# Merging the value projection and paired state corrections in the decoder's scan phase, with new PSUM banks and a start-state copy on ScalarE

A Trainium2 kernel in raw Bass, reviewed for correctness before it was run.

## The reference

~~~python
import numpy as np
import jax
import jax.numpy as jnp
def _softmax(x, axis=-1):
    return jax.nn.softmax(x, axis=axis)
def _gelu(x):
    return jax.nn.gelu(x, approximate=True)
def _silu(x):
    return jax.nn.silu(x)
def _sigmoid(x):
    return jax.nn.sigmoid(x)
def _layernorm(x, axis=-1, eps=1e-05):
    m = jnp.mean(x, axis=axis, keepdims=True)
    v = jnp.var(x, axis=axis, keepdims=True)
    return (x - m) / jnp.sqrt(v + eps)
def _scatter_add(tgt, idx, src, axis=0):
    return tgt.at[idx].add(src)
def _segment_sum(src, seg, n):
    return jax.ops.segment_sum(src, seg, n)
kernel_name = 'mk_decoder_postln_d1_seqx_r4_52bafe'
def setup_inputs(seed: int=0):
    np.random.seed(seed)
    _w = jnp.asarray
    def _rec_inputs():
        import jax
        import jax.numpy as jnp
        _rk = jax.random.key(seed)
        x = -0.0002928 + 1 * jax.random.normal(jax.random.fold_in(_rk, 1), (2, 1024, 256), jnp.float32)
        _lenS = 1024 - jax.random.randint(jax.random.fold_in(_rk, 7), (2,), 0, max(1, 1024 // 4) + 1, jnp.int32)
        _lenS2 = 64 - jax.random.randint(jax.random.fold_in(_rk, 8), (2,), 0, max(1, 64 // 4) + 1, jnp.int32)
        _ctx_1024P = jax.random.normal(jax.random.fold_in(_rk, 11), (2, 16, 256), jnp.float32)
        _ctx_1024c = jax.random.dirichlet(jax.random.fold_in(_rk, 511), 0.3 * jnp.ones((16,), jnp.float32), (2, 64))
        _ctx_1024t = jnp.einsum('bsk,bkd->bsd', _ctx_1024c, _ctx_1024P)
        _ctx_1024t = _ctx_1024t * jax.lax.rsqrt(jnp.mean(jnp.square(_ctx_1024t)) + 1e-12) * 0.953939
        ctx_1024 = 4.13588e-05 + 0.999923 * (_ctx_1024t + 0.3 * jax.random.normal(jax.random.fold_in(_rk, 611), (2, 64, 256), jnp.float32))
        return (x, ctx_1024)
    x, ctx_1024 = _rec_inputs()
    def _L0_attn_setup():
        import jax, jax.numpy as jnp
        import numpy as np
        B, T, D_MODEL, D_STATE = (8, 512, 256, 64)
        key = jax.random.key(seed)
        ks = jax.random.split(key, 10)
        def lecun(k, shape):
            fan_in = shape[0]
            return jax.random.normal(k, shape, dtype=jnp.float32) / jnp.sqrt(jnp.float32(fan_in))
        return {'x': jax.random.normal(ks[0], (B, T, D_MODEL), dtype=jnp.float32), 'W_in': lecun(ks[1], (D_MODEL, D_STATE)), 'b_in': jnp.zeros((D_STATE,), dtype=jnp.float32), 'W_gate': lecun(ks[2], (D_MODEL, D_MODEL)), 'b_gate': jnp.zeros((D_MODEL,), dtype=jnp.float32), 'W_out': lecun(ks[3], (D_MODEL, D_MODEL)), 'b_out': jnp.zeros((D_MODEL,), dtype=jnp.float32), 'A': lecun(ks[4], (D_STATE, D_STATE)) * 0.1, 'Bm': lecun(ks[5], (D_STATE, D_STATE)), 'C': lecun(ks[6], (D_MODEL, D_STATE)), 'D': lecun(ks[7], (D_MODEL, D_STATE))}
    _L0_attn_all = _L0_attn_setup()
    _L0_attn_in = {k: v for k, v in _L0_attn_all.items() if k in ('W_in', 'b_in', 'W_gate', 'b_gate', 'W_out', 'b_out', 'A', 'Bm', 'C', 'D')}
    del _L0_attn_all
    def _L0_xattn_setup():
        import jax, jax.numpy as jnp
        import numpy as np
        import math
        EMBED_DIM = 256
        NUM_HEADS = 16
        D_K = EMBED_DIM // NUM_HEADS
        B, S_DEC, S_ENC = (4, 256, 512)
        key = jax.random.key(seed)
        ks = jax.random.split(key, 12)
        s = 1.0 / math.sqrt(EMBED_DIM)
        return {'Q_decoder': jax.random.normal(ks[0], (B, S_DEC, EMBED_DIM), jnp.float32), 'K_encoder': jax.random.normal(ks[1], (B, S_ENC, EMBED_DIM), jnp.float32), 'V_encoder': jax.random.normal(ks[2], (B, S_ENC, EMBED_DIM), jnp.float32), 'Wq': jax.random.normal(ks[3], (EMBED_DIM, EMBED_DIM), jnp.float32) * s, 'bq': jnp.zeros((EMBED_DIM,), jnp.float32), 'Wk': jax.random.normal(ks[4], (EMBED_DIM, EMBED_DIM), jnp.float32) * s, 'bk': jnp.zeros((EMBED_DIM,), jnp.float32), 'Wv': jax.random.normal(ks[5], (EMBED_DIM, EMBED_DIM), jnp.float32) * s, 'bv': jnp.zeros((EMBED_DIM,), jnp.float32), 'Wo': jax.random.normal(ks[6], (EMBED_DIM, EMBED_DIM), jnp.float32) * s, 'bo': jnp.zeros((EMBED_DIM,), jnp.float32)}
    _L0_xattn_all = _L0_xattn_setup()
    _L0_xattn_in = {k: v for k, v in _L0_xattn_all.items() if k in ('Wq', 'bq', 'Wk', 'bk', 'Wv', 'bv', 'Wo', 'bo')}
    del _L0_xattn_all
    def _L0_ffn_setup():
        import jax, jax.numpy as jnp
        import numpy as np
        B, S, H = (4, 512, 256)
        E = 8
        GS = 2
        NG = E // GS
        F = int(H * 4 * (2.0 / 3.0))
        key = jax.random.key(seed)
        ks = jax.random.split(key, 7)
        sc_h = 1.0 / np.sqrt(H)
        sc_f = 1.0 / np.sqrt(F)
        return {'x': jax.random.normal(ks[0], (B, S, H), dtype=jnp.float32), 'Wr': jax.random.normal(ks[1], (H, E), dtype=jnp.float32) * sc_h, 'br': jnp.zeros((E,), dtype=jnp.float32), 'W_up': jax.random.normal(ks[2], (NG, H, F), dtype=jnp.float32) * sc_h, 'b_up': jax.random.normal(ks[3], (NG, F), dtype=jnp.float32) * 0.01, 'W_down': jax.random.normal(ks[4], (E, F, H), dtype=jnp.float32) * sc_f, 'b_down': jax.random.normal(ks[5], (E, H), dtype=jnp.float32) * 0.01}
    _L0_ffn_all = _L0_ffn_setup()
    _L0_ffn_in = {k: v for k, v in _L0_ffn_all.items() if k in ('Wr', 'br', 'W_up', 'b_up', 'W_down', 'b_down')}
    del _L0_ffn_all
    return {'x': x, 'ctx_1024': ctx_1024, 'L0_attn_W_in': _L0_attn_in['W_in'], 'L0_attn_b_in': _L0_attn_in['b_in'], 'L0_attn_W_gate': _L0_attn_in['W_gate'], 'L0_attn_b_gate': _L0_attn_in['b_gate'], 'L0_attn_W_out': _L0_attn_in['W_out'], 'L0_attn_b_out': _L0_attn_in['b_out'], 'L0_attn_A': _L0_attn_in['A'], 'L0_attn_Bm': _L0_attn_in['Bm'], 'L0_attn_C': _L0_attn_in['C'], 'L0_attn_D': _L0_attn_in['D'], 'L0_xattn_Wq': _L0_xattn_in['Wq'], 'L0_xattn_bq': _L0_xattn_in['bq'], 'L0_xattn_Wk': _L0_xattn_in['Wk'], 'L0_xattn_bk': _L0_xattn_in['bk'], 'L0_xattn_Wv': _L0_xattn_in['Wv'], 'L0_xattn_bv': _L0_xattn_in['bv'], 'L0_xattn_Wo': _L0_xattn_in['Wo'], 'L0_xattn_bo': _L0_xattn_in['bo'], 'L0_ffn_Wr': _L0_ffn_in['Wr'], 'L0_ffn_br': _L0_ffn_in['br'], 'L0_ffn_W_up': _L0_ffn_in['W_up'], 'L0_ffn_b_up': _L0_ffn_in['b_up'], 'L0_ffn_W_down': _L0_ffn_in['W_down'], 'L0_ffn_b_down': _L0_ffn_in['b_down']}
def reference(x, ctx_1024, L0_attn_W_in, L0_attn_b_in, L0_attn_W_gate, L0_attn_b_gate, L0_attn_W_out, L0_attn_b_out, L0_attn_A, L0_attn_Bm, L0_attn_C, L0_attn_D, L0_xattn_Wq, L0_xattn_bq, L0_xattn_Wk, L0_xattn_bk, L0_xattn_Wv, L0_xattn_bv, L0_xattn_Wo, L0_xattn_bo, L0_ffn_Wr, L0_ffn_br, L0_ffn_W_up, L0_ffn_b_up, L0_ffn_W_down, L0_ffn_b_down):
    import jax
    import jax.numpy as jnp
    def _L0_attn_ref(x, W_in, b_in, W_gate, b_gate, W_out, b_out, A, Bm, C, D):
        import jax, jax.numpy as jnp
        import numpy as np
        B, T, D_MODEL, D_STATE = (8, 512, 256, 64)
        u = x @ W_in + b_in
        gate = jax.nn.sigmoid(x @ W_gate + b_gate)
        u_t_first = jnp.swapaxes(u, 0, 1)
        h0 = jnp.zeros((x.shape[0], A.shape[0]), dtype=x.dtype)
        def step(h, u_t):
            h = h @ A + u_t @ Bm
            return (h, h)
        _, hs = jax.lax.scan(step, h0, u_t_first)
        hs = jnp.swapaxes(hs, 0, 1)
        y = jnp.einsum('btn,dn->btd', hs, C) + jnp.einsum('btn,dn->btd', u, D)
        y = y * gate
        return y @ W_out + b_out
    def _L0_xattn_ref(Q_decoder, K_encoder, V_encoder, Wq, bq, Wk, bk, Wv, bv, Wo, bo):
        import jax, jax.numpy as jnp
        import numpy as np
        import math
        EMBED_DIM = 256
        NUM_HEADS = 16
        D_K = EMBED_DIM // NUM_HEADS
        B, S_DEC, S_ENC = (4, 256, 512)
        b, sd, d = Q_decoder.shape
        se = K_encoder.shape[1]
        Q = (Q_decoder @ Wq + bq).reshape(b, sd, NUM_HEADS, D_K).transpose(0, 2, 1, 3)
        K = (K_encoder @ Wk + bk).reshape(b, se, NUM_HEADS, D_K).transpose(0, 2, 1, 3)
        V = (V_encoder @ Wv + bv).reshape(b, se, NUM_HEADS, D_K).transpose(0, 2, 1, 3)
        scores = jnp.einsum('bhqd,bhkd->bhqk', Q, K) / math.sqrt(D_K)
        attn = jax.nn.softmax(scores, axis=-1)
        out = jnp.einsum('bhqk,bhkd->bhqd', attn, V)
        out = out.transpose(0, 2, 1, 3).reshape(b, sd, d)
        return out @ Wo + bo
    def _L0_ffn_ref(x, Wr, br, W_up, b_up, W_down, b_down):
        import jax, jax.numpy as jnp
        import numpy as np
        B, S, H = (4, 512, 256)
        E = 8
        GS = 2
        NG = E // GS
        F = int(H * 4 * (2.0 / 3.0))
        b, s, h = x.shape
        n_tok = b * s
        k = n_tok // E
        xf = x.reshape(n_tok, h)
        logits = xf @ Wr + br
        Sm = jax.nn.softmax(logits, axis=-1)
        G_t, idx_t = jax.lax.top_k(Sm.T, k)
        G = G_t.T
        idx = idx_t.T
        tokens = xf[idx]
        group = jnp.arange(E) // GS
        Wu = W_up[group]
        bu = b_up[group]
        mid = jax.nn.silu(jnp.einsum('keh,ehf->kef', tokens, Wu) + bu)
        out = jnp.einsum('kef,efh->keh', mid, W_down) + b_down
        y = jnp.zeros_like(xf).at[idx].add(G[..., None] * out)
        return y.reshape(b, s, h)
    x = _layernorm(x + _L0_attn_ref(x, L0_attn_W_in, L0_attn_b_in, L0_attn_W_gate, L0_attn_b_gate, L0_attn_W_out, L0_attn_b_out, L0_attn_A, L0_attn_Bm, L0_attn_C, L0_attn_D), axis=-1)
    x = _layernorm(x + _L0_xattn_ref(x, ctx_1024, ctx_1024, L0_xattn_Wq, L0_xattn_bq, L0_xattn_Wk, L0_xattn_bk, L0_xattn_Wv, L0_xattn_bv, L0_xattn_Wo, L0_xattn_bo), axis=-1)
    x = _layernorm(x + _L0_ffn_ref(x, L0_ffn_Wr, L0_ffn_br, L0_ffn_W_up, L0_ffn_b_up, L0_ffn_W_down, L0_ffn_b_down), axis=-1)
    return x
_drawn_inputs = setup_inputs
def setup_inputs(seed=0):
    import zlib
    import numpy as np
    out = dict(_drawn_inputs(seed))
    spreads = {'L0_attn_b_in': (0.0, 0.1),
     'L0_attn_b_gate': (0.0, 0.378),
     'L0_attn_b_out': (0.0, 0.1),
     'L0_xattn_bq': (0.0, 0.1),
     'L0_xattn_bk': (0.0, 2.0),
     'L0_xattn_bv': (0.0, 0.1),
     'L0_xattn_bo': (0.0, 0.1),
     'L0_ffn_br': (0.0, 0.1)}
    factors = {'L0_ffn_b_up': 25.417, 'L0_ffn_b_down': 8.0}
    for name, (base, spread) in spreads.items():
        noise = np.random.default_rng([zlib.crc32(name.encode()), seed]).standard_normal(out[name].shape)
        drawn = base * np.exp(spread * noise) if base else spread * noise
        out[name] = jnp.asarray(drawn.astype(out[name].dtype))
    for name, factor in factors.items():
        out[name] = (out[name] * factor).astype(out[name].dtype)
    return out
~~~

## The kernel before

This version passed the check below.

Parts that the change does not touch are left out, as marked.

~~~python
from contextlib import ExitStack
import concourse.bass as bass
from concourse import mybir
def decoder_block(
    nc, x, ctx, w_in, b_in, w_gate, b_gate, w_out, b_out, a_mat, b_mat, c_mat, d_mat,
    wq, bq, wk, bk, wv, bv, wo, bo, wr, br, w_up, b_up, w_down, b_down, out,
):
    F32, F32R, BF16 = mybir.dt.float32, mybir.dt.float32r, mybir.dt.bfloat16
    F16 = mybir.dt.float16
    I32, U32 = mybir.dt.int32, mybir.dt.uint32
    I16 = mybir.dt.int16
    ALU, ACT, AX = mybir.AluOpType, mybir.ActivationFunctionType, mybir.AxisListType
    B, T, D = x.shape
    P = 128
    KC = D // P
    TOK = B * T
    L = 8
    CH = T // L
    NT = TOK // P
    NB = 4
    BLK = TOK // NB
    TPB = BLK // P
    NS = w_in.shape[1]
    SE = ctx.shape[1]
    DK = 16
    HD = D // DK
    PR = HD // 2
    E = wr.shape[1]
    TOP = TOK // E
    NG = w_up.shape[0]
    GS = E // NG
    F = w_up.shape[2]
    FC = -(-F // P)
    FP = FC * P
    FR = F - (FC - 1) * P
    assert 3 * FR + 2 == P
    RW = D + E
    EPS = 1e-5
    SCALE = DK ** -0.5
    ROUNDS = 15
    HIGH_ROUNDS = 7
    STEP = [2.0 ** (28 - 2 * r) for r in range(ROUNDS)]
    UNIT = [2.0 ** 16 if r < HIGH_ROUNDS else 1.0 for r in range(ROUNDS)]
    KQ = 3 * 32
    FAR = 4096
    PAIR = 2
    PAIRS = E // PAIR
    PR_ROWS = 16 * PAIR
    LAG = {"z1": -5, "mx": 2, "nmt": 6, "sc": 7, "pv": 11, "att": 12, "z2": 13, "x2t": 14, "lg": 15}
    LOW_BY_DVE = 2
    EARLY_ROWS = 3
    LAST_THIRD = (8, 10, 12)
    SECOND_LATER = 2
    SECOND_LAST = 4
    CENTRE_UNIT = -4
    RAW_UNIT = NT + LAG["sc"]
    UNITS = range(LAG["z1"], NT + LAG["lg"] + 1)
    LEVELS = [1 << k for k in range(7)]
    SOFTMAX_AT = (slice(0, NT - TPB), slice(NT - TPB, NT))
    es = ExitStack()
    with es:
        def dram(name, shape):
            return nc.dram_tensor(name, shape, F32, kind="Internal").ap()
# ... lines 64 to 127 left out
        LGT = place("LGT", [P, P], F32)
# ... lines 129 to 136 left out
        X = place("X", [P, NT, RW], F32)
# ... lines 138 to 140 left out
        XH = place("XH", [P, NB, KC, BLK], F32R)
        XL = place("XL", [P, NB, KC, BLK], F32R)
        QH = place("QH", [P, 2, KC, BLK], F32R, offset_of["XH"])
        QL = place("QL", [P, 2, KC, BLK], F32R, offset_of["XL"])
        HU = place("HU", [P, TOK], F32)
        NMT = place("NMT", [P, 2, BLK], F32R, offset_of["HU"])
# ... lines 147 to 151 left out
        G = place("G", [P, NB, KC, BLK], F32)
        QS = place("QS", [P, 2, PR, BLK], F32R)
        PT0 = place("PT0", [P, PR, BLK], F32)
        PT = [PT0, PT1]
        WIN = [place(n, [P, KC, P], F32R) for n in ("WINH", "WINL")]
        WG = [place(n, [P, KC, D], F32R) for n in ("WGH", "WGL")]
        WOUT = place("WOUT", [P, KC, D], F32)
        WQ = place("WQ", [P, KC, D], F32)
        WO = [place(n, [P, KC, D], F32R) for n in ("WOH", "WOL")]
        W1 = place("W1", [P, D], F32)
        KS = place("KS", [P, PR, B, P], F32R)
        KM = place("KM", [P, B, KC, HD // KC, SE], F32R)
        VB = place("VB", [P, B, PR, 2, DK + 1], F32)
        ATT = place("ATT", [P, TPB, D], F32)
        ATH = place("ATH", [P, 2, KC, P], F32R)
        ATL = place("ATL", [P, 2, KC, P], F32R)
        PW = place("PW", [NS, L + 1, NS], F32, offset_of["ATT"])
        PB = place("PB", [NS, 6, NS], F32, end_of["PW"])
        TW = place("TW", [NS, 9, NS], F32)
        HS = place("HS", [NS, B, CH + 1], F32)
        NMF = place("NMF", [P, TPB, HD], F32)
        NMS = place("NMS", [P, 2, TPB, PR, 2, 2], F32R)
        REC = place("REC", [P, 2, HD], F32)
        SEL = place("SEL", [32, PR, P], F32R)
# ... lines 176 to 181 left out
        stage = [offset_of["QS"]]
        def staged(name, shape, dt=F32):
            t = place(name, shape, dt, stage[0])
            stage[0] = end_of[name]
            assert stage[0] <= end_of["PT0"]
            return t
        win_s = staged("win_s", [P, KC, P])
        wg_s = staged("wg_s", [P, KC, D])
        wo_s = staged("wo_s", [P, KC, D])
        wk_s = staged("wk_s", [P, KC, D])
        wv_s = staged("wv_s", [P, KC, D])
        ab2_s = staged("ab2_s", [P, P])
        ab_s = ab2_s[:, 0:NS]
        zb_s = staged("zb_s", [P, P])
        mx_s = staged("mx_s", [P, P])
        cd_s = staged("cd_s", [P, KC, P])
        cdt_s = staged("cdt_s", [P, D])
        ctx_s = staged("ctx_s", [P, D])
        ctd_s = staged("ctd_s", [P, KC, B, 2, SE])
        kt_s = staged("kt_s", [P, KC, B * SE])
        kf_s = staged("kf_s", [P, KC, B, 2, SE])
        kh_s = staged("kh_s", [P, KC, B, 2, SE], F32R)
        kl_s = staged("kl_s", [P, KC, B, 2, SE], F32R)
        sel_s = staged("sel_s", [32, PR, 2, SE])
        top[0] = PHASE3
        idx = place("idx", [P, NT], I32)
        WUR = place("WUR", [P, 2, KC, FP], F32)
        WDR = place("WDR", [P, 2, FC, D], F32)
        XG = place("XG", [P, NT, RW], F32)
        assert end_of["WDR"] <= offset_of["X1_2"]
        FTH = place("FTH", [P, 4, KC, TOP], F32R, offset_of["X"])
        FTL = place("FTL", [P, 4, KC, TOP], F32R, end_of["FTH"])
        ML = place("ML", [P, 4, FC, TOP], F32R)
        MH = place("MH", [P, 4, FC, TOP], F32R)
        OHH = place("OHH", [P, PAIRS, NT, 16, PAIR], F16, offset_of["MH"] + 2 * FC * TOP * 4)
        OHL = place("OHL", [P, PAIRS, NT, 16, PAIR], F16, end_of["OHH"])
        OHT = place("OHT", [P, PAIRS, NT, 16, PAIR], F16, end_of["OHL"])
        token_b = place("token_b", [P, NT, PR_ROWS], F16, offset_of["MH"] + FC * TOP * 4)
        assert end_of["OHT"] <= end_of["MH"]
        WUH = place("WUH", [P, 2, KC, FP], F32R)
        WUL = place("WUL", [P, 2, KC, FP], F32R)
        WDH = place("WDH", [P, 3, FC, D], F32R)
        WDL = place("WDL", [P, 3, FC, D], F32R)
        OUT = place("OUT", [P, 4, D], F32)
        Y = place("Y", [P, NT, D], F32)
        ROWS = [place("ROWS0", [P, TOK], F32R, offset_of["WUR"]), place("ROWS1", [P, TOK], F32R)]
        row_id = place("row_id", [P, TOK], I32, offset_of["Y"])
        own_row = place("own_row", [P, 2], F32)
        OUTH = place("OUTH", [P, 2, D], F32R, end_of["ROWS0"])
        OUTL = place("OUTL", [P, 2, D], F32R, end_of["OUTH"])
        BY_PE = 4
        assert end_of["OUTL"] <= end_of["WUR"]
        LAST_GROUPS = ((0, 4), (4, 4), (8, 4), (12, 2), (14, 2))
        LAST_BY_ACT = 3
        top[0] = offset_of["ML"]
        bits = place("bits", [P, 2, P], I32)
        HV = place("HV", [P, P], F32)
        LV = place("LV", [P, P], F32)
# ... lines 240 to 260 left out
        bank = [es.enter_context(nc.psum_tensor(f"bank{k}", [P, 512], F32)) for k in range(8)]
# ... lines 262 to 265 left out
        def sem(name):
            return es.enter_context(nc.semaphore(name))
# ... lines 268 to 288 left out
        POWERS = [1 << k for k in range(9)]
# ... lines 290 to 303 left out
        CARRY_GATES = {0: [(0, 0)], 1: [(0, 1)], 4: [(1, 0)], 5: [(1, 1)], 6: [(2, 0)]}
        TABLES_AT = {19: (0, 1), 20: (3, 2), 21: (4,), 22: (5, 6), 23: (7, 8), 24: (9,)}
        GATE_UNITS = {-1: (4, 5), 2: (6,), 3: (7,)}
        GATE_BANKS = (2, 3, 5, 4, 2, 3, 4, 5)
        Y_BANKS = ((2, 3), (2, 3), (4, 5), (4, 5))
        Q_BANK = 1
        POWER_AT = {j: POWERS[4 + j] for j in range(L // 2)}
        POWER_LAST = 0
        for j in range(L // 2):
            product(("step", j), 6 + j % 2)
            product(("pw", POWER_AT[j]), 4)
            product(("tw", POWER_AT[j]), 5)
        KT_AT = {0: 0, 1: 1}
        V_AT = {2: 0, 3: 1}
        for k in range(len(LEVELS)):
            product(("carry", k), 6 + k % 2)
            if k == POWER_LAST:
                product(("pw", POWERS[-1]), 4)
            for q, half in CARRY_GATES.get(k, ()):
                if half == 0:
                    product(("gate", q), GATE_BANKS[q])
            if k in KT_AT:
                product(("kt", KT_AT[k]), KT_AT[k])
            if k in V_AT:
                product(("v", V_AT[k]), 4 + V_AT[k])
        for q in range(4):
            product(("cor", q), 6 + q % 2)
        Y_UNIT = {2: 1, 3: 5}
        def y_products(n):
            for c in range(KC):
                product(("y", n, c), Y_BANKS[n][c])
        y_products(0)
        product(("gate", 3), GATE_BANKS[3])
        y_products(1)
        for g in UNITS:
            n = block_of(g, "x1t")
            if n is not None:
                for c in range(KC):
                    product(("x1t", n, c), c)
# ... lines 343 to 384 left out
        FPAIRS = FC // 2
# ... lines 386 to 397 left out
        UP_BANKS = (0, 1, 2, 7)
# ... lines 399 to 414 left out
        def wait_filled(eng, name):
            k, u = turn_of[name]
            eng.wait_ge(filled[k], u + 1)
        def wait_moved(eng, name):
            k, u = turn_of[name]
            eng.wait_ge(moved[k], u + 1)
        def wait_up_low(eng, g):
            eng.wait_ge(*((wu_lo_pool, 1) if g == 0 else (wu_lo_dve, g)))
# ... lines 423 to 454 left out
        KS_IN = 16 * 3 * (PR // KC)
# ... lines 456 to 776 left out
        def _(act):
            link = chain(act, act_step)
            with nc.allow_non_contiguous_dma(reason="short bias columns"):
# ... lines 780 to 782 left out
                act.dma_start(ab2_s[NS:P, 0:NS], b_mat).then_inc(ab_in, 16)
                act.dma_start(PW[:, 1, :], a_mat).then_inc(ab_in, 16)
                act.dma_start(b_in_c[NS:P, :], b_in.rearrange("(p a) -> p a", a=1)).then_inc(b_in_in, 16)
            def whole(w, src, arrived):
                act.wait_ge(arrived, 16)
                act.activation(w[0][:], src[:], ACT.Copy).then_inc(w_hi, 1)
            whole(WIN, win_s, win_in)
            def x_high(n):
                for c in range(KC):
                    wait_filled(act, ("xt", n, c))
                    act.activation(XH[:, n, c], bank_of(("xt", n, c))[:], ACT.Copy).then_inc(xh_made, 1)
            x_high(0)
            for n in range(NB):
# ... lines 796 to 800 left out
                act.activation(HU[NS:P, n * BLK:(n + 1) * BLK], bank_of(("u", n))[NS:P, :], ACT.Identity,
                               bias=b_in_c[NS:P, :]).then_inc(sem_moved(("u", n)), 1)
                m = POWERS[n]
                wait_filled(act, ("tw", m))
                act.activation(TW[:, n + 1, :], bank[5][0:NS, 0:NS], ACT.Copy).then_inc(moved[5], 1)
                if n == 1:
                    whole(WG, wg_s, wg_in)
            whole(WO, wo_s, wo_in)
            def gate_out(g):
                n, c = g // 2, g % 2
                wait_filled(act, ("gate", g))
                act.activation(G[:, n, c], bank_of(("gate", g))[:], ACT.Sigmoid,
                               bias=b_gate_c[:, c:c + 1]).then_inc(sem_moved(("gate", g)), 1)
            hu4 = HU[0:NS, :].rearrange("p (b i c) -> p b i c", b=B, i=L)
            for j in range(L // 2):
                name = ("step", j)
                wait_filled(act, name)
                act.activation(hu4[:, :, 2 * j + 1, :], bank_of(name)[0:NS, 0:B * CH].rearrange("p (b c) -> p b c", b=B),
                               ACT.Copy).then_inc(odd_out, 1)
                m = POWER_AT[j]
                wait_filled(act, ("tw", m))
                act.activation(TW[:, 5 + j, :], bank[5][0:NS, 0:NS], ACT.Copy).then_inc(moved[5], 1)
                if j == 1:
                    wait_filled(act, "cd")
                    act.activation(cdt_s[:], bank[0][:, 0:D], ACT.Copy).then_inc(moved[0], 1)
                    wait_filled(act, "ctx")
                    for c in range(KC):
                        got = bank[1][:, c * P:(c + 1) * P].rearrange("p (b s) -> p b s", b=B)
                        last = act.activation(ctd_s[:, c], got.unsqueeze(2).to_broadcast([P, B, 2, SE]), ACT.Copy)
                    last.then_inc(moved[1], 1)
            act.wait_ge(bias1_in, 16 * 3)
            act.wait_ge(kv_in, 80)
            act.wait_ge(head_masks, 1)
            for k in range(len(LEVELS)):
                for q, half in CARRY_GATES.get(k, ()):
                    if half == 1:
                        gate_out(q)
                if k == 2:
                    wait_filled(act, "w1")
                    act.activation(W1[:], bank[3][:, 0:D], ACT.Copy).then_inc(moved[3], 1)
                if k in KT_AT:
                    c = KT_AT[k]
                    wait_filled(act, ("kt", c))
                    act.activation(kt_s[:, c], bank[c][:, 0:B * SE], ACT.Identity, bias=bk_c[:, c:c + 1])\
                        .then_inc(moved[c], 1)
                if k == 2:
                    wait_moved(act, ("kt", 0))
                    wait_moved(act, ("kt", 1))
                    got = kt_s[:].rearrange("p c (b s) -> p c b s", b=B)
                    for h in range(2):
                        act.activation(kf_s[:, :, :, h, :], got, ACT.Copy, scale=half_mask[:, h:h + 1])\
                            .then_inc(kf_made, 1)
                if k == 3:
                    act.wait_ge(kf_made, 2)
                    act.activation(kh_s[:], kf_s[:], ACT.Copy).then_inc(kh_made, 1)
            gate_out(2)
            gate_out(3)
            def normalise(which, t):
                k = norm_at[which, t]
                act.wait_ge(*((ln_scale, t + 1) if which == 1 else (ln3_shift, t // 4 + 1)))
                r = Y[:, t, :] if which == 3 else X[:, t, 0:D]
                act.activation(r, added(t) if which == 3 else r, ACT.Identity, bias=shift[:, k:k + 1], scale=rstd[:, k:k + 1])\
                    .then_inc(ln1_out if which == 1 else ln3_out, 1)
            def exps(m, j):
                if j == 0 and m == 0:
                    act.wait_ge(ks_in, KS_IN)
                    act.wait_ge(km_made, 4)
                if j == 0 and m == 1:
# ... lines 869 to 873 left out
                act.activation(PT[m % 2][:, j, :], bank_of(("sc", m, j))[:], ACT.Exp, scale=SCALE)\
                    .then_inc(sem_moved(("sc", m, j)), 1)
            def down_high(e, part=None):
                if part in (None, 0):
# ... lines 878 to 883 left out
                if part in (None, 3):
                    act.activation(WDH[:, e % 3, FC - 1], WDR[:, e % 2, FC - 1], ACT.Identity,
                                   bias=stack_one[:, 1:2], scale=stack_sign[:, 1:2]).then_inc(wd_hi, 1)
            def up_high(g, part=None, half=None):
                if part in (None, 0) and half in (None, 0):
# ... lines 889 to 893 left out
                if part is None:
                    act.activation(WUH[:, g % 2], WUR[:, g % 2], ACT.Copy).then_inc(wu_hi, 1)
                else:
                    at = slice(0, FP) if half is None else slice(half * FP // 2, (half + 1) * FP // 2)
# ... lines 898 to 903 left out
            for g in UNITS:
                n = block_of(g, "x1t")
                if n is not None:
                    for c in range(KC):
                        wait_filled(act, ("x1t", n, c))
                        if n >= 2:
                            wait_filled(act, ("gate", 2 * n))
                            wait_filled(act, ("gate", 2 * n + 1))
                        act.activation(X1[n][:, c], bank[c][:], ACT.Copy).then_inc(moved[c], 1)
                if live(g - 1, "z1"):
                    normalise(1, g - 1 - LAG["z1"])
                for q in GATE_UNITS.get(g, ()):
                    gate_out(q)
                for half in range(2):
# ... lines 918 to 920 left out
                    if half == 0 and block_of(g, "nmt") is not None:
# ... lines 922 to 929 left out
                        elif n >= 2:
                            wait_filled(act, ("sc", n - 2, 1))
                        act.activation(QS[KQ:P, n % 2, 0, :], bank[0][0:32, :], ACT.Copy).then_inc(qm_made, 1)
                        act.activation(NMT[0:32, n % 2, :], bank[0][0:32, :], ACT.Copy).then_inc(moved[0], 1)
                        wait_moved(act, ("nmt", n))
                        act.activation(QS[KQ:P, n % 2, 1, :], NMT[0:32, n % 2, :].bitcast(F32), ACT.Copy)\
                            .then_inc(qm_made, 1)
                for c in range(KC):
                    n = block_of(g - c, "q")
                    if n is not None:
# ... lines 940 to 943 left out
                        act.activation(QH[:, n % 2, c], bank_of(("q", n, c))[:], ACT.Identity,
                                       bias=bq_c[:, c:c + 1]).then_inc(q_hi, 1)
                if live(g, "att"):
                    t = g - LAG["att"]
# ... lines 948 to 1067 left out
        def _(pe):
# ... lines 1069 to 1089 left out
            ALLP = slice(None)
# ... lines 1091 to 1107 left out
            def x_transposed(n):
                pe.wait_ge(x_in[n], 16)
                for c in range(KC):
                    o = turn(("xt", n, c))
                    for s in range(TPB):
                        last = pe.transpose(o[:, s * P:(s + 1) * P], X[:, TPB * n + s, c * P:(c + 1) * P], ident[:])
                    last.then_inc(sem_filled(("xt", n, c)), 1)
            pe.wait_ge(ones_made, 1)
            keep_busy(4, 9)
            pe.wait_ge(ident_made, 1)
            x_transposed(0)
            for n in range(NB):
                if n + 1 < NB:
                    x_transposed(n + 1)
                if n == 0:
                    pe.wait_ge(ab_in, 48)
                    o = turn("ab")
                    pe.transpose(o[0:NS, 0:P], ab_s, ident[:]).then_inc(filled[3], 1)
                    pe.wait_ge(w_hi, 1)
                    pe.wait_ge(w_lo, 1)
# ... lines 1128 to 1130 left out
                split_matmuls(o[:, :], [
                    (both(WIN, ALLP, c, ALLP), (XH[:, n, c], XL[:, n, c])) for c in range(KC)
                ]).then_inc(sem_filled(("u", n)), 1)
                power(POWERS[n])
            def scan_constants():
                pe.wait_ge(cd_in, 32)
                o = turn("cd")
                for c in range(KC):
                    last = pe.transpose(o[:, c * P:(c + 1) * P], cd_s[:, c, :], ident[:])
                last.then_inc(filled[0], 1)
                pe.wait_ge(kv_in, 80)
                o = turn("ctx")
                for c in range(KC):
                    last = pe.transpose(o[:, c * P:(c + 1) * P], ctx_s[:, c * P:(c + 1) * P], ident[:])
                last.then_inc(filled[1], 1)
            def output_weight():
                o = turn("w1")
                wait_moved(pe, "cd")
                pe.wait_ge(mx_made, 1)
                pe.matmul(o[:, 0:D], mx_s[:], cdt_s[:], start=True, stop=True).then_inc(filled[3], 1)
            hu4 = HU[:].rearrange("p (b i c) -> p b i c", b=B, i=L)
            for n in range(NB):
                wait_moved(pe, ("u", n))
            pe.wait_ge(starts_zero, 1)
            def gate_half(g, half):
# ... lines 1156 to 1161 left out
                if half == 1:
                    last.then_inc(sem_filled(("gate", g)), 1)
            pe.wait_ge(zb_made, 1)
            pe.wait_ge(w_hi, 2)
            for j in range(L // 2):
# ... lines 1167 to 1173 left out
                pe.matmul(states, ab2_s[:], hu4[:, :, 2 * j, :], start=False, stop=True)\
                    .then_inc(sem_filled(("step", j)), 1)
                power(POWER_AT[j])
                if j == 1:
                    scan_constants()
            for k, d in enumerate(LEVELS):
                o = turn(("carry", k))
                if k:
                    wait_moved(pe, ("carry", k - 1))
                else:
                    wait_moved(pe, ("step", L // 2 - 1))
# ... lines 1185 to 1189 left out
                pe.matmul(o[0:NS, 0:B * (CH - d)], own, HS[:, :, 1:1 + CH - d], start=True, stop=True)\
                    .then_inc(sem_filled(("carry", k)), 1)
                if k == POWER_LAST:
                    power(POWERS[-1])
                    pe.wait_ge(w_lo, 2)
                if k == 2:
                    output_weight()
                for q, half in CARRY_GATES.get(k, ()):
                    gate_half(q, half)
                if k in KT_AT:
                    m = KT_AT[k]
                    o = turn(("kt", m))
                    wait_moved(pe, "ctx")
                    for c in range(KC):
                        last = pe.matmul(o[:, 0:B * SE], wk_s[:, c, m * P:(m + 1) * P], ctd_s[:, c, :, 0, :],
                                         start=(c == 0), stop=(c == KC - 1))
                    last.then_inc(filled[m], 1)
                if k in V_AT:
                    b = V_AT[k]
                    o = turn(("v", b))
                    for c in range(KC):
                        last = pe.matmul(o[:, 0:D], ctd_s[:, c, b].rearrange("p r s -> p (r s)"), wv_s[:, c, :],
                                         start=(c == 0), stop=(c == KC - 1))
                    last.then_inc(filled[4 + b], 1)
            wait_moved(pe, ("carry", len(LEVELS) - 1))
            for q in range(4):
                o = turn(("cor", q))
                for i in range(2 * q, 2 * q + 2):
                    if i:
                        last = pe.matmul(o[0:NS, (i % 2) * B * CH:(i % 2 + 1) * B * CH], PW[:, i, :], HS[:, :, 0:CH],
                                         start=True, stop=True)
                last.then_inc(sem_filled(("cor", q)), 1)
            wait_moved(pe, "w1")
            pe.wait_ge(w_lo, 3)
            pe.wait_ge(wout_in, 16)
            pe.wait_ge(wq_in, 16)
            def state_output(n):
                pe.wait_ge(h_start, 1)
                wait_moved(pe, ("cor", 2 * (n % 2)))
                wait_moved(pe, ("cor", 2 * (n % 2) + 1))
                for c in range(KC):
                    o = turn(("y", n, c))
                    pe.matmul(o[:, :], W1[:, c * P:(c + 1) * P], HU[:, n * BLK:(n + 1) * BLK], start=True, stop=True)\
                        .then_inc(sem_filled(("y", n, c)), 1)
            state_output(0)
            gate_half(2, 1)
# ... lines 1236 to 1238 left out
            def mixer_out(t):
                n, s = t // TPB, t % TPB
                o = turn(("z1", t))
                for c in range(KC):
                    if s == 0:
                        wait_moved(pe, ("y", n, c))
                    last = pe.matmul(o[:, 0:D], G[:, n, c, s * P:(s + 1) * P], WOUT[:, c, :],
                                     start=(c == 0), stop=(c == KC - 1))
                last.then_inc(sem_filled(("z1", t)), 1)
            def transposed(n):
                pe.wait_ge(ln1_out, TPB * (n + 1))
                for c in range(KC):
                    o = turn(("x1t", n, c))
                    for s in range(TPB):
                        last = pe.transpose(o[:, s * P:(s + 1) * P], X[:, TPB * n + s, c * P:(c + 1) * P], ident[:])
                    last.then_inc(filled[c], 1)
            def queries(n, c):
                o = turn(("q", n, c))
                for k in range(KC):
                    wait_moved(pe, ("x1t", n, k))
                    last = pe.matmul(o[:, :], WQ[:, k, c * P:(c + 1) * P], X1[n][:, k],
                                     start=(k == 0), stop=(k == KC - 1))
                last.then_inc(sem_filled(("q", n, c)), 1)
            def high_scores(t, c):
                n, s = t // TPB, t % TPB
# ... lines 1264 to 1268 left out
                pe.matmul(o[:, :], QH[:, n % 2, c, s * P:(s + 1) * P],
                          KM[:, n // 2, c].rearrange("p h k -> p (h k)"), start=True, stop=True)\
                    .then_inc(sem_filled(("mx", t, c)), 1)
            def maxima_transposed(n):
                pe.wait_ge(nm_made, TPB * (n + 1))
                o = turn(("nmt", n))
                for s in range(TPB):
                    last = pe.transpose(o[0:32, s * P:(s + 1) * P],
                                        NMS[:, n % 2, s].rearrange("p j l h -> p (j l h)").bitcast(F32), ident[:])
                last.then_inc(filled[0], 1)
            def scores(m, j):
                r = m % 2
# ... lines 1281 to 1283 left out
                    pe.wait_ge(qs_in[r], 16 * 3 * 4 * (m // 2 + 1))
                if j < 2:
                    pe.wait_ge(qm_made, 2 * m + j + 1)
                else:
                    pe.wait_ge(qm_in[r], 16 * (m // 2 + 1))
                o = turn(("sc", m, j))
                pe.matmul(o[:, :], KS[:, j, m // 2, :], QS[:, r, j, :], start=True, stop=True)\
                    .then_inc(sem_filled(("sc", m, j)), 1)
            def weighted(t, half):
                m, s = t // TPB, t % TPB
                o = turn(("pv", t)) if half == 0 else bank_of(("pv", t))
                if t == 0 and half == 0:
                    pe.wait_ge(vb_made, 2)
                    wait_moved(pe, ("v", 1))
                for j in range(4 * half, 4 * half + 4):
                    if s == 0:
                        wait_moved(pe, ("sc", m, j))
                    last = pe.matmul(o[:, j * 34:(j + 1) * 34], PT[m % 2][:, j, s * P:(s + 1) * P],
                                     VB[:, m // 2, j].rearrange("p h d -> p (h d)"), start=True, stop=True)
                if half == 1:
                    last.then_inc(sem_filled(("pv", t)), 1)
            def attention_transposed(t):
                wait_moved(pe, ("pv", t))
                o = turn(("att", t))
                for c in range(KC):
                    last = pe.transpose(o[:, c * P:(c + 1) * P], ATT[:, t % TPB, c * P:(c + 1) * P], ident[:])
                last.then_inc(sem_filled(("att", t)), 1)
            def attention_out(t):
                o = turn(("z2", t))
                wait_moved(pe, ("att", t))
                split_matmuls(o[:, 0:D], [
                    ((ATH[:, t % 2, c], ATL[:, t % 2, c]), both(WO, ALLP, c, ALLP)) for c in range(KC)
                ]).then_inc(sem_filled(("z2", t)), 1)
            def x2_transposed(t):
                wait_moved(pe, ("z2", t))
                o = turn(("x2t", t))
                for c in range(KC):
                    last = pe.transpose(o[:, c * P:(c + 1) * P], X[:, t, c * P:(c + 1) * P], ident[:])
                last.then_inc(sem_filled(("x2t", t)), 1)
            def router_sums():
                pe.wait_ge(bias2_in, 16 * (6 + NG))
                pe.wait_ge(pool_consts, 1)
                o = turn("wrm")
                for c in range(KC):
                    last = pe.matmul(o[:, 0:32], ones_f[:], wr_s[:, c, :], start=(c == 0), stop=(c == KC - 1))
                last.then_inc(sem_filled("wrm"), 1)
            def logits(n, parts):
                if n == 0:
# ... lines 1332 to 1338 left out
                if TPB - 1 in parts:
                    last.then_inc(sem_filled(("lg", n)), 1)
            def logits_transposed(n):
                o = turn(("lgt", n))
                wait_moved(pe, ("lg", n))
                pe.transpose(o[:, 0:P], LGT[:], ident[:]).then_inc(sem_filled(("lgt", n)), 1)
            for g in UNITS:
                if live(g, "z1"):
# ... lines 1347 to 1388 left out
            o = turn("st")
            pe.transpose(o[:, 0:P], S2[:].rearrange("p t e -> p (t e)"), ident[:]).then_inc(filled[0], 1)
            pe.wait_ge(masks_made, 1)
            for r in range(ROUNDS):
# ... lines 1393 to 1534 left out
        def _(dve):
# ... lines 1536 to 1556 left out
            wait_filled(dve, "ab")
            dve.tensor_copy(mx_s[0:NS, :], bank[3][0:NS, 0:P]).then_inc(moved[3], 1)
            wait_moved(dve, "ab")
            dve.tensor_copy(TW[:, 0, :], mx_s[0:NS, 0:NS]).then_inc(tw1_made, 1)
            for n in range(NB):
# ... lines 1562 to 1571 left out
                dve.tensor_copy(to, bank[4][0:NS, 0:width * NS].rearrange("p (k n) -> p k n", n=NS))\
                    .then_inc(moved[4], 1)
            low(WG, wg_s, 2)
            def masks(part):
# ... lines 1576 to 1617 left out
            for j in range(L // 2):
# ... lines 1619 to 1621 left out
                dst = hu4[:, :, 2 * j + 2, :] if 2 * j + 2 < L else HS[:, :, 1:CH + 1]
                dve.tensor_copy(dst, got).then_inc(sem_moved(name), 1)
                wait_filled(dve, ("pw", POWER_AT[j]))
                dve.tensor_copy(PB[:, j + 1, :], bank[4][0:NS, 0:NS]).then_inc(moved[4], 1)
                if j == L // 2 - 1:
                    low(WO, wo_s, 3)
            for k, d in enumerate(LEVELS):
                name = ("carry", k)
                wait_filled(dve, name)
                if k == 0:
                    wait_moved(dve, ("step", L // 2 - 1))
                else:
                    wait_moved(dve, ("carry", k - 1))
                dve.tensor_tensor(HS[:, :, 1 + d:CH + 1], HS[:, :, 1 + d:CH + 1],
                                  bank_of(name)[0:NS, 0:B * (CH - d)].rearrange("p (b c) -> p b c", b=B), ALU.add)\
                    .then_inc(sem_moved(name), 1)
                if k == POWER_LAST:
                    wait_filled(dve, ("pw", POWERS[-1]))
                    dve.tensor_copy(PB[:, L // 2 + 1, :], bank[4][0:NS, 0:NS]).then_inc(moved[4], 1)
                if k in V_AT:
                    b = V_AT[k]
                    wait_filled(dve, ("v", b))
                    dve.wait_ge(vb_init, 2)
                    dve.wait_ge(kv_in, 80)
                    got, bias = [w.rearrange("p (j h d) -> p j h d", j=PR, h=2) for w in (bank[4 + b][:, 0:D], bv_all[:])]
                    dve.tensor_tensor(VB[0:SE, b, :, 0, 0:DK], got[0:SE, :, 0, :], bias[0:SE, :, 0, :], ALU.add)\
                        .then_inc(vb_made, 1)
                    dve.tensor_tensor(VB[SE:P, b, :, 1, 0:DK], got[SE:P, :, 1, :], bias[SE:P, :, 1, :], ALU.add)\
                        .then_inc(moved[4 + b], 1)
            wait_moved(dve, ("carry", len(LEVELS) - 1))
            dve.tensor_copy(hu4[:, :, 0, :], HS[:, :, 0:CH]).then_inc(h_start, 1)
            dve.wait_ge(odd_out, L // 2)
            for q in range(4):
                name = ("cor", q)
                wait_filled(dve, name)
                i0 = 1 if q == 0 else 0
                to = hu4[:, :, 2 * q + i0:2 * q + 2, :]
                got = bank_of(name)[0:NS, :].rearrange("p (i b c) -> p b i c", i=2, b=B)[:, :, i0:, :]
                dve.tensor_tensor(to, to, got, ALU.add).then_inc(sem_moved(name), 1)
            def gated(n):
                for c in range(KC):
                    wait_filled(dve, ("y", n, c))
                    wait_moved(dve, ("gate", 2 * n + c))
                    dve.tensor_tensor(G[:, n, c], bank_of(("y", n, c))[:], G[:, n, c], ALU.mult)\
                        .then_inc(sem_moved(("y", n, c)), 1)
            gated(0)
            gated(1)
            def add(which, t, name):
                if t % TPB == 0:
                    dve.wait_ge(xb_added if which == 1 else bo_added, t // TPB + 1)
                wait_filled(dve, name)
                r = X[:, t, 0:D]
                dve.tensor_tensor(r, bank_of(name)[:, 0:D], r, ALU.add).then_inc(sem_moved(name), 1)
            def statistics(which, t, name):
                wait_moved(dve, name)
# ... lines 1677 to 1682 left out
            def maxima(t, c):
# ... lines 1684 to 1686 left out
                dve.tensor_reduce(NMF[:, t % 2, c * half:(c + 1) * half],
                                  bank_of(name)[:].rearrange("p (h k) -> p h k", k=SE), AX.X, ALU.max,
                                  negate=True).then_inc(sem_moved(name), 1)
            def by_pair(t):
                return NMF[:, t % 2, :].rearrange("p (j h) -> p j h", h=2)
# ... lines 1692 to 1703 left out
            def biased(n):
# ... lines 1705 to 1713 left out
                dve.tensor_tensor(to, to, br_all[:].unsqueeze(1).to_broadcast([P, TPB, E]), ALU.add)\
                    .then_inc(sem_moved(("lgt", n)), 1)
            def centred():
                wait_filled(dve, "wrm")
                dve.scalar_tensor_tensor(wr_s[:], bank_of("wrm")[:, 0:32].unsqueeze(1).to_broadcast([P, KC, 32]), -1.0 / D,
                                         wr_s[:], ALU.mult, ALU.add).then_inc(sem_moved("wrm"), 1)
            LATE = NT - 3
            def largest(part):
# ... lines 1722 to 1735 left out
            def inverse_sums(t):
                wait_filled(dve, ("pv", t))
                dve.reciprocal(REC[:, t % 2, :].unsqueeze(2), weighted_sums(t)[:, :, DK:DK + 1]).then_inc(rec_made, 1)
            def attended(t):
                dve.wait_ge(rec_made, t + 1)
                if t >= TPB:
                    wait_filled(dve, ("att", t - TPB))
                dve.tensor_tensor(ATT[:, t % TPB, :].rearrange("p (h d) -> p h d", d=DK), weighted_sums(t)[:, :, 0:DK],
                                  REC[:, t % 2, :].unsqueeze(2).to_broadcast([P, HD, DK]), ALU.mult)\
                    .then_inc(sem_moved(("pv", t)), 1)
            for g in UNITS:
                z1, mx, pv, z2 = [g - LAG[k] for k in ("z1", "mx", "pv", "z2")]
# ... lines 1748 to 2032 left out
_INPUTS = ["x", "ctx_1024", "L0_attn_W_in", "L0_attn_b_in", "L0_attn_W_gate", "L0_attn_b_gate", "L0_attn_W_out",
# ... lines 2034 to 2036 left out
def kernel(**inputs):
# ... lines 2038 to 2042 left out
    for name in _INPUTS:
        a = np.ascontiguousarray(inputs[name])
        arrays[f"in_{name}"] = a
        args.append(nc.dram_tensor(f"in_{name}", a.shape, mybir.dt.from_np(a.dtype), kind="ExternalInput").ap())
    out = nc.dram_tensor("out", arrays["in_x"].shape, mybir.dt.float32, kind="ExternalOutput").ap()
# ... lines 2048 to 2050 left out
~~~

## The change

The context transpose is kept once instead of duplicated per head half, so one matmul gives the values of both batches, and VectorE moves each batch's 64 rows to the head half that needs them. The scan corrections for two positions are computed by one matmul whose stationary operand holds two powers side by side, and the four corrections get banks 6, 7, 0 and 1 so that they need not wait for one another. The copy of chunk start states into `HU` goes to ScalarE, which takes it off VectorE's critical chain.

~~~diff
--- before.py
+++ after.py
@@ -196,9 +196,9 @@
         mx_s = staged("mx_s", [P, P])
         cd_s = staged("cd_s", [P, KC, P])
         cdt_s = staged("cdt_s", [P, D])
         ctx_s = staged("ctx_s", [P, D])
-        ctd_s = staged("ctd_s", [P, KC, B, 2, SE])
+        ctd_s = staged("ctd_s", [P, KC, B * SE])
         kt_s = staged("kt_s", [P, KC, B * SE])
         kf_s = staged("kf_s", [P, KC, B, 2, SE])
         kh_s = staged("kh_s", [P, KC, B, 2, SE], F32R)
         kl_s = staged("kl_s", [P, KC, B, 2, SE], F32R)
@@ -313,9 +313,9 @@
             product(("step", j), 6 + j % 2)
             product(("pw", POWER_AT[j]), 4)
             product(("tw", POWER_AT[j]), 5)
         KT_AT = {0: 0, 1: 1}
-        V_AT = {2: 0, 3: 1}
+        V_LEVEL = 2
         for k in range(len(LEVELS)):
             product(("carry", k), 6 + k % 2)
             if k == POWER_LAST:
                 product(("pw", POWERS[-1]), 4)
@@ -323,12 +323,12 @@
                 if half == 0:
                     product(("gate", q), GATE_BANKS[q])
             if k in KT_AT:
                 product(("kt", KT_AT[k]), KT_AT[k])
-            if k in V_AT:
-                product(("v", V_AT[k]), 4 + V_AT[k])
+            if k == V_LEVEL:
+                product("v", 4)
         for q in range(4):
-            product(("cor", q), 6 + q % 2)
+            product(("cor", q), (6, 7, 0, 1)[q])
         Y_UNIT = {2: 1, 3: 5}
         def y_products(n):
             for c in range(KC):
                 product(("y", n, c), Y_BANKS[n][c])
@@ -823,11 +823,9 @@
                 if j == 1:
                     wait_filled(act, "cd")
                     act.activation(cdt_s[:], bank[0][:, 0:D], ACT.Copy).then_inc(moved[0], 1)
                     wait_filled(act, "ctx")
-                    for c in range(KC):
-                        got = bank[1][:, c * P:(c + 1) * P].rearrange("p (b s) -> p b s", b=B)
-                        last = act.activation(ctd_s[:, c], got.unsqueeze(2).to_broadcast([P, B, 2, SE]), ACT.Copy)
+                    last = act.activation(ctd_s[:], bank[1][:, 0:KC * P].rearrange("p (c n) -> p c n", c=KC), ACT.Copy)
                     last.then_inc(moved[1], 1)
             act.wait_ge(bias1_in, 16 * 3)
             act.wait_ge(kv_in, 80)
             act.wait_ge(head_masks, 1)
@@ -852,8 +850,11 @@
                             .then_inc(kf_made, 1)
                 if k == 3:
                     act.wait_ge(kf_made, 2)
                     act.activation(kh_s[:], kf_s[:], ACT.Copy).then_inc(kh_made, 1)
+            wait_moved(act, ("carry", len(LEVELS) - 1))
+            act.activation(HU[0:NS, :].rearrange("p (b i c) -> p b i c", b=B, i=L)[:, :, 0, :], HS[:, :, 0:CH],
+                           ACT.Copy).then_inc(h_start, 1)
             gate_out(2)
             gate_out(3)
             def normalise(which, t):
                 k = norm_at[which, t]
@@ -1200,25 +1201,24 @@
                     m = KT_AT[k]
                     o = turn(("kt", m))
                     wait_moved(pe, "ctx")
                     for c in range(KC):
-                        last = pe.matmul(o[:, 0:B * SE], wk_s[:, c, m * P:(m + 1) * P], ctd_s[:, c, :, 0, :],
+                        last = pe.matmul(o[:, 0:B * SE], wk_s[:, c, m * P:(m + 1) * P], ctd_s[:, c],
                                          start=(c == 0), stop=(c == KC - 1))
                     last.then_inc(filled[m], 1)
-                if k in V_AT:
-                    b = V_AT[k]
-                    o = turn(("v", b))
+                if k == V_LEVEL:
+                    o = turn("v")
                     for c in range(KC):
-                        last = pe.matmul(o[:, 0:D], ctd_s[:, c, b].rearrange("p r s -> p (r s)"), wv_s[:, c, :],
-                                         start=(c == 0), stop=(c == KC - 1))
-                    last.then_inc(filled[4 + b], 1)
+                        last = pe.matmul(o[:, 0:D], ctd_s[:, c], wv_s[:, c, :], start=(c == 0), stop=(c == KC - 1))
+                    last.then_inc(sem_filled("v"), 1)
             wait_moved(pe, ("carry", len(LEVELS) - 1))
             for q in range(4):
                 o = turn(("cor", q))
-                for i in range(2 * q, 2 * q + 2):
-                    if i:
-                        last = pe.matmul(o[0:NS, (i % 2) * B * CH:(i % 2 + 1) * B * CH], PW[:, i, :], HS[:, :, 0:CH],
-                                         start=True, stop=True)
+                if q == 0:
+                    last = pe.matmul(o[0:NS, 0:B * CH], PW[:, 1, :], HS[:, :, 0:CH], start=True, stop=True)
+                else:
+                    last = pe.matmul(o[:, 0:B * CH], PW[:, 2 * q:2 * q + 2, :].rearrange("p i n -> p (i n)"),
+                                     HS[:, :, 0:CH], start=True, stop=True)
                 last.then_inc(sem_filled(("cor", q)), 1)
             wait_moved(pe, "w1")
             pe.wait_ge(w_lo, 3)
             pe.wait_ge(wout_in, 16)
@@ -1292,10 +1292,10 @@
             def weighted(t, half):
                 m, s = t // TPB, t % TPB
                 o = turn(("pv", t)) if half == 0 else bank_of(("pv", t))
                 if t == 0 and half == 0:
-                    pe.wait_ge(vb_made, 2)
-                    wait_moved(pe, ("v", 1))
+                    pe.wait_ge(vb_made, 3)
+                    wait_moved(pe, "v")
                 for j in range(4 * half, 4 * half + 4):
                     if s == 0:
                         wait_moved(pe, ("sc", m, j))
                     last = pe.matmul(o[:, j * 34:(j + 1) * 34], PT[m % 2][:, j, s * P:(s + 1) * P],
@@ -1637,28 +1637,32 @@
                     .then_inc(sem_moved(name), 1)
                 if k == POWER_LAST:
                     wait_filled(dve, ("pw", POWERS[-1]))
                     dve.tensor_copy(PB[:, L // 2 + 1, :], bank[4][0:NS, 0:NS]).then_inc(moved[4], 1)
-                if k in V_AT:
-                    b = V_AT[k]
-                    wait_filled(dve, ("v", b))
-                    dve.wait_ge(vb_init, 2)
-                    dve.wait_ge(kv_in, 80)
-                    got, bias = [w.rearrange("p (j h d) -> p j h d", j=PR, h=2) for w in (bank[4 + b][:, 0:D], bv_all[:])]
-                    dve.tensor_tensor(VB[0:SE, b, :, 0, 0:DK], got[0:SE, :, 0, :], bias[0:SE, :, 0, :], ALU.add)\
-                        .then_inc(vb_made, 1)
-                    dve.tensor_tensor(VB[SE:P, b, :, 1, 0:DK], got[SE:P, :, 1, :], bias[SE:P, :, 1, :], ALU.add)\
-                        .then_inc(moved[4 + b], 1)
+                if k in (V_LEVEL, V_LEVEL + 1):
+                    b = k - V_LEVEL
+                    if b == 0:
+                        wait_filled(dve, "v")
+                        dve.wait_ge(vb_init, 2)
+                        dve.wait_ge(kv_in, 80)
+                    rows = slice(b * SE, (b + 1) * SE)
+                    got, bias = [w.rearrange("p (j h d) -> p j h d", j=PR, h=2) for w in (bank[4][:, 0:D], bv_all[:])]
+                    for h in range(2):
+                        to = VB[h * SE:(h + 1) * SE, b, :, h, 0:DK]
+                        dve.tensor_tensor(to, got[rows, :, h, :], bias[rows, :, h, :], ALU.add)\
+                            .then_inc(*((moved[4], 1) if b and h else (vb_made, 1)))
             wait_moved(dve, ("carry", len(LEVELS) - 1))
-            dve.tensor_copy(hu4[:, :, 0, :], HS[:, :, 0:CH]).then_inc(h_start, 1)
             dve.wait_ge(odd_out, L // 2)
             for q in range(4):
                 name = ("cor", q)
                 wait_filled(dve, name)
-                i0 = 1 if q == 0 else 0
-                to = hu4[:, :, 2 * q + i0:2 * q + 2, :]
-                got = bank_of(name)[0:NS, :].rearrange("p (i b c) -> p b i c", i=2, b=B)[:, :, i0:, :]
-                dve.tensor_tensor(to, to, got, ALU.add).then_inc(sem_moved(name), 1)
+                for i in range(2 * q, 2 * q + 2):
+                    if i:
+                        to = hu4[:, :, i, :]
+                        rows = slice(NS, P) if q and i % 2 else slice(0, NS)
+                        got = bank_of(name)[rows, 0:B * CH].rearrange("p (b c) -> p b c", b=B)
+                        last = dve.tensor_tensor(to, to, got, ALU.add)
+                last.then_inc(sem_moved(name), 1)
             def gated(n):
                 for c in range(KC):
                     wait_filled(dve, ("y", n, c))
                     wait_moved(dve, ("gate", 2 * n + c))
~~~

## The check

The check is the build for the chip, then a run in the instruction-level simulator with its race detector on. The run must end, and the outputs must be finite and agree with the reference within bounds. The ways it can end:

A. it passes
B. a data race: two accesses to the same memory (SBUF, PSUM or DRAM) that nothing orders, a PSUM bank conflict among them
C. a semaphore race: a wait that different increments can meet, or an increment or clear that is not ordered with a wait and can change what the wait sees
D. deadlock or hang: instructions wait on each other for ever, whether the build finds the cycle, the simulator stops, or the run times out
E. NaN or inf turns up in an output or on the way
F. wrong values: finite, but they differ from the reference by more than the check allows
G. a read of memory that was never written or still holds another tile's data, or an access out of bounds
H. the build refuses the kernel: no space, an operand or instruction that the hardware rules do not allow, or a check of the builder such as low-precision accumulation
I. the chip stops the program with an error

## The review, before the run

**Value product.** `ctd_s[:, c]` is [128, (b s)], so `pe.matmul(o[:, 0:D], ctd_s[:, c], wv_s[:, c, :])` puts batch b's keys on partitions 64b to 64b+63. VectorE reads `got[rows, :, h, :]` with `rows = slice(b * SE, (b + 1) * SE)` and writes `VB[h * SE:(h + 1) * SE, b, :, h, 0:DK]`. Both sides are [64, 8, 16], and all four (b, h) pairs are covered. The bias uses the same rows as the PSUM input, and only the output changes partitions, between starts 0 and 64. The zeros and the last column still come from whatever raises `vb_init`.

**Its semaphores.** `vb_made` rises three times and `moved[4]` once, on the last of the four adds. `weighted` waits `vb_made` for 3 and `wait_moved(pe, "v")`. Bank 4 carries the last power, then "v", then gate 3. Gate 3's turn therefore waits until level 3 has drained the second half. Bank 5 simply loses one turn, and turn numbers are derived from the product list.

**Key product.** The right operand is now `ctd_s[:, c]`, in the same (b s) order as before. The single ACT copy raises `moved[1]` once.

**Corrections.** `PW[:, 2 * q:2 * q + 2, :]` as (i n) is [64, 128], so the even position lands on rows 0–63 and the odd one on 64–127, over 256 columns. For q = 0 only position 1 is computed, on rows 0–63. The reader's `slice(NS, P) if q and i % 2 else slice(0, NS)` matches this. No unwritten PSUM is read.

**Input partitions.** Odd positions from 3 on pair an SBUF input at partition 0 with a PSUM input at 64. The Trainium skill's VectorE page limits the equal-start check to SBUF inputs, so this is legal. There is also one PSUM input per instruction, as required.

**Completion.** For q ≥ 1 only the second add carries the increment. The earlier kernel relied on in-order completion in the same way for its two ACT copies into `ctd_s`, and it passed.

**Banks 0 and 1.** The order is cd/ctx, kt, cor 2/3, x1t, with `wrm` between cor 2 and x1t on bank 0. The kt products are drained by ACT, and `turn(("cor", q))` waits for that. DVE then raises `moved[0]` and `moved[1]`, and x1t waits for those. Increments from the two engines are chained through PE, so no wait can be met by the wrong one. `state_output(n)` waits cor 2(n%2) and the next, which are exactly the four positions of block n.

**Start states.** ACT waits `("carry", 6)`, the last write to `HS`, and then writes `HU[0:NS]` at position 0.
- PE's only earlier read of that slice is step 0, whose filled count ACT has already waited for.
- The first zeroing is ordered through `starts_zero` and PE.
- PE waits `h_start` before the y products.
- DVE's corrections skip position 0.

**Deadlock.** Carry 6 needs PE and DVE, ACT work earlier in program order, and GpSimd work and loads that do not wait for the copy. ACT's `gate_out(2)` comes after the copy, and PE's `gate_half(2, 1)` comes after `state_output(0)`, which needs that copy. There is no cycle.

**Least trusted place: the staged layout.** By sizes, without padding, `ctd_s` shrinks by 1024 bytes, so `kt_s` moves to 14848–15872 and `kf_s` to 15872–17920 within `QS`. `QS[:, 0, 7]` spans 14336–16384. The first 512 bytes of `kf_s` now lie under query slot 0, where formerly they were under slot 1. The block-0 `QS` writes must follow all reads of `kf_s`. ACT's read precedes its `q_hi` increments. The engine that makes `kl_s` is not shown, but the `KS` transfers need its result, and an issuer that also loads `QS` would already be ordered behind it. `kh_s` and `kl_s` stay wholly in slot 1.

**Numerics.** The products and their float32 operands are unchanged.

A 85%, B 6%, C 1%, D 2%, E 0.5%, F 1.5%, G 1%, H 2.5%, I 0.5%.

Forecast: A

## The result

The version passed the check. It also gave the right result on a Trainium2 chip.

## An earlier try

An earlier version of this change was refused by the build:

~~~text
AssertionError: matmul: the stationary operand (lhsT) lowers to [[512, 128], [128, 2], [1, 64]], which must be a [K, M] pattern with exactly one free dimension (got 3 dims including the partition dim); slice or rearrange lhsT so its free dims merge (the compiler back end: "RHS AP can only have one free dimension")
  line 2054, in kernel: decoder_block(nc, *args, out)
  line 1070, in decoder_block: @block.tensor
  line 1213, in _: last = pe.matmul(o[:, 0:D], ctd_s[:, c, :, 0, :], wv_s[:, c, :], start=(c == 0), stop=(c == KC - 1))
~~~

From that version to this one:

~~~diff
--- before.py
+++ after.py
@@ -191,19 +191,19 @@
         wk_s = staged("wk_s", [P, KC, D])
         wv_s = staged("wv_s", [P, KC, D])
         ab2_s = staged("ab2_s", [P, P])
         ab_s = ab2_s[:, 0:NS]
         zb_s = staged("zb_s", [P, P])
         mx_s = staged("mx_s", [P, P])
         cd_s = staged("cd_s", [P, KC, P])
         cdt_s = staged("cdt_s", [P, D])
         ctx_s = staged("ctx_s", [P, D])
-        ctd_s = staged("ctd_s", [P, KC, B, 2, SE])
+        ctd_s = staged("ctd_s", [P, KC, B * SE])
         kt_s = staged("kt_s", [P, KC, B * SE])
         kf_s = staged("kf_s", [P, KC, B, 2, SE])
         kh_s = staged("kh_s", [P, KC, B, 2, SE], F32R)
         kl_s = staged("kl_s", [P, KC, B, 2, SE], F32R)
         sel_s = staged("sel_s", [32, PR, 2, SE])
         top[0] = PHASE3
         idx = place("idx", [P, NT], I32)
         WUR = place("WUR", [P, 2, KC, FP], F32)
         WDR = place("WDR", [P, 2, FC, D], F32)
@@ -818,21 +818,19 @@
                 act.activation(hu4[:, :, 2 * j + 1, :], bank_of(name)[0:NS, 0:B * CH].rearrange("p (b c) -> p b c", b=B),
                                ACT.Copy).then_inc(odd_out, 1)
                 m = POWER_AT[j]
                 wait_filled(act, ("tw", m))
                 act.activation(TW[:, 5 + j, :], bank[5][0:NS, 0:NS], ACT.Copy).then_inc(moved[5], 1)
                 if j == 1:
                     wait_filled(act, "cd")
                     act.activation(cdt_s[:], bank[0][:, 0:D], ACT.Copy).then_inc(moved[0], 1)
                     wait_filled(act, "ctx")
-                    for c in range(KC):
-                        got = bank[1][:, c * P:(c + 1) * P].rearrange("p (b s) -> p b s", b=B)
-                        last = act.activation(ctd_s[:, c], got.unsqueeze(2).to_broadcast([P, B, 2, SE]), ACT.Copy)
+                    last = act.activation(ctd_s[:], bank[1][:, 0:KC * P].rearrange("p (c n) -> p c n", c=KC), ACT.Copy)
                     last.then_inc(moved[1], 1)
             act.wait_ge(bias1_in, 16 * 3)
             act.wait_ge(kv_in, 80)
             act.wait_ge(head_masks, 1)
             for k in range(len(LEVELS)):
                 for q, half in CARRY_GATES.get(k, ()):
                     if half == 1:
                         gate_out(q)
                 if k == 2:
@@ -1198,25 +1196,25 @@
                 if k == 2:
                     output_weight()
                 for q, half in CARRY_GATES.get(k, ()):
                     gate_half(q, half)
                 if k in KT_AT:
                     m = KT_AT[k]
                     o = turn(("kt", m))
                     wait_moved(pe, "ctx")
                     for c in range(KC):
-                        last = pe.matmul(o[:, 0:B * SE], wk_s[:, c, m * P:(m + 1) * P], ctd_s[:, c, :, 0, :],
+                        last = pe.matmul(o[:, 0:B * SE], wk_s[:, c, m * P:(m + 1) * P], ctd_s[:, c],
                                          start=(c == 0), stop=(c == KC - 1))
                     last.then_inc(filled[m], 1)
                 if k == V_LEVEL:
                     o = turn("v")
                     for c in range(KC):
-                        last = pe.matmul(o[:, 0:D], ctd_s[:, c, :, 0, :], wv_s[:, c, :], start=(c == 0), stop=(c == KC - 1))
+                        last = pe.matmul(o[:, 0:D], ctd_s[:, c], wv_s[:, c, :], start=(c == 0), stop=(c == KC - 1))
                     last.then_inc(sem_filled("v"), 1)
             wait_moved(pe, ("carry", len(LEVELS) - 1))
             for q in range(4):
                 o = turn(("cor", q))
                 if q == 0:
                     last = pe.matmul(o[0:NS, 0:B * CH], PW[:, 1, :], HS[:, :, 0:CH], start=True, stop=True)
                 else:
                     last = pe.matmul(o[:, 0:B * CH], PW[:, 2 * q:2 * q + 2, :].rearrange("p i n -> p (i n)"),
                                      HS[:, :, 0:CH], start=True, stop=True)
~~~

## Why

**Stationary operand of the value product.** The earlier try decides this place. It kept `ctd_s` as [P, KC, B, 2, SE] and passed `ctd_s[:, c, :, 0, :]` as the stationary operand. That view lowers to `[[512, 128], [128, 2], [1, 64]]`. The batches are 128 elements apart with only 64 used, so the two free dimensions cannot merge, and the build refused the matmul.

The same view was accepted as the moving operand of the key product in the version before, which passed. The rule therefore concerns the stationary side. The present `staged("ctd_s", [P, KC, B * SE])` leaves one run of 128 elements per c. `PW[:, 2 * q:2 * q + 2, :].rearrange("p i n -> p (i n)")` merges too, because two adjacent blocks of 64 are taken whole.

**Rows of the corrections.** For q of 1 to 3, the even position comes out on partitions 0–63 and the odd one on 64–127. For q = 0 only position 1 is computed, on partitions 0–63. `slice(NS, P) if q and i % 2 else slice(0, NS)` follows this. Without the `q and`, position 1 would read rows 64–127 of bank 6, which this turn never writes (not run).

**Banks 0 and 1.** `(6, 7, 0, 1)[q]` puts corrections 2 and 3 after the key products. ACT drains kt and raises `moved[0]` and `moved[1]`. PE's `turn(("cor", q))` waits for that, DVE drains the correction and raises the same semaphore, and PE fills x1t only afterwards. Each increment is chained to the next through PE, so two engines raising one semaphore cannot meet each other's wait.

**Bank 4 and `VB`.** Four adds move the values, two at level 2 and two at level 3. `(moved[4], 1) if b and h else (vb_made, 1)` gives three `vb_made` and one `moved[4]`. PE waits `pe.wait_ge(vb_made, 3)` and `wait_moved(pe, "v")`. Raising `moved[4]` at level 2 as well would put every later count on that semaphore one too high, so the wait of `gated(1)` for gate 3 could pass before ACT had written it (not run).

**The start-state copy.** ACT waits `wait_moved(act, ("carry", len(LEVELS) - 1))`, copies, raises `h_start`, and only then runs `gate_out(2)`. In PE's order, `state_output(0)` with `pe.wait_ge(h_start, 1)` stands before `gate_half(2, 1)`, which fills gate 2. Had the copy been placed after `gate_out(2)`, ACT would wait for gate 2 while PE waited for `h_start`, and neither could go on (not run). DVE's own copy is gone and its corrections still skip position 0, now through `if i:`, so the copy has no second writer at that stage.

**The shifted staging area.** `ctd_s` is 1024 bytes smaller per partition. By the printed sizes, the first 512 bytes of `kf_s` now lie under query slot 0 of `QS`. The lines that make `kl_s` and load `QS` are left out. The clean run with the race detector shows no unordered access there, but not which wait provides the order.

**Not settled.** The error margin and any gain in time are not shown. The slips above are reasoned from the code and were not tried.

## On a chip

The run on a Trainium2 chip also gave the right result, which a simulator pass alone leaves open for real engine timing. By the Trainium skill's VectorE page, the hang it describes needs a Vector instruction with two SBUF tensor inputs in different quadrants, and each changed add takes one input from SBUF and one from PSUM. One good run does not measure how much timing slack the hand-written semaphores have.

## The review in hindsight

The forecast was right. The deciding steps were the turn order of banks 0 and 1 ("Increments from the two engines are chained through PE") and the place of the copy ahead of `gate_out(2)`, with `state_output(0)` ahead of `gate_half(2, 1)`. The byte sums for the staging area agree with the printed sizes.

Two steps were thinner than the rest. The review said that "`ctd_s[:, c]` is [128, (b s)]" but never said that a stationary operand must have one free dimension, which is the rule that stopped the earlier try. It reached the right shape without naming the risk in it. The completion of the unmarked first correction add, on VectorE, was argued by analogy with two copies on ScalarE; order on the VectorE queue should have been argued for itself.

## What to carry to other kernels

When an operand becomes the stationary side of a matmul without `perf_mode=DoubleRow`, write out its strides: all its free dimensions must merge into one, even if the same view was accepted as the moving operand. When a copy moves to another engine, list the waits that stand before it in that engine's order and check that what they need does not depend on the copy. When results go to other banks or share one bank, list the turns of each bank with the engine that drains each, and recount the increments.
